# A change to a kernel

A Trainium2 kernel in Tile for eight cores. Each change is traced through the code before it is run; then its result is given, and at the end why.

## The inputs

From the reference program:

~~~python
kernel_name = 'mk_xattn_seq_d1_seqx_r4_d19f26'
~~~

The reference program's inputs, by name, type and shape, before any split over the cores:

~~~text
x: bfloat16 [32, 256, 256]
ctx_768: bfloat16 [32, 120, 192]
L0_xattn_wq1: bfloat16 [256, 1024]
L0_xattn_wk1: bfloat16 [256, 1024]
L0_xattn_wv1: bfloat16 [256, 1024]
L0_xattn_wo1: bfloat16 [1024, 256]
L0_xattn_bo1: bfloat16 [256]
L0_xattn_g1: bfloat16 [256]
L0_xattn_b1: bfloat16 [256]
L0_xattn_wq2: bfloat16 [256, 1024]
L0_xattn_wk2: bfloat16 [192, 1024]
L0_xattn_wv2: bfloat16 [192, 1024]
L0_xattn_wo2: bfloat16 [1024, 256]
L0_xattn_bo2: bfloat16 [256]
L0_xattn_g2: bfloat16 [256]
L0_xattn_b2: bfloat16 [256]
L0_xattn_w_ff1: bfloat16 [256, 2048]
L0_xattn_b_ff1: bfloat16 [2048]
L0_xattn_w_ff2: bfloat16 [1024, 256]
L0_xattn_b_ff2: bfloat16 [256]
L0_xattn_g3: bfloat16 [256]
L0_xattn_b3: bfloat16 [256]
~~~

## The kernel

This version passes the check below.

~~~python
import concourse.bass as bass
import concourse.tile as tile
from concourse import mybir
from concourse.libnrt import ArmIdentity, PhysicalAddress, get_dma_mask_from_physical, logical_to_physical_core_id
from concourse.masks import make_identity
BF = mybir.dt.bfloat16
F32 = mybir.dt.float32
I32 = mybir.dt.int32
ACT = mybir.ActivationFunctionType
ALU = mybir.AluOpType
AX = mybir.AxisListType
P = "L0_xattn_"
NB = 4
H = 16
SK2 = 120
EPS = 1e-5
SCALE = 64 ** -0.5
GROUPS = [list(range(8))]
PE = mybir.EngineType.PE
RLO, RHI = 2.0**-60, 2.0**60
ARMS = 512
def routes():
    table, incs = [], set()
    for k in range(ARMS):
        arm = ArmIdentity(k, n=ARMS)
        r = arm.logical % 8
        phys = logical_to_physical_core_id(arm.logical - r, arm.node_id_4, trn_type="TRN2")
        mask = get_dma_mask_from_physical(k % 128, phys)
        incs.add((r, bin(mask).count("1")))
        table.append((r, PhysicalAddress.from_phys(phys, node_id=arm.node_id_4), mask))
    assert len(incs) == 8, incs
    return table, sum(n for _, n in incs)
ROUTE, NSEND = routes()
def input_shard_spec():
    ax = ("core_a", "core_b", "hbm")
    return {"x": (ax, None, None), "ctx_768": (ax, None, None)}
def kernel(tc, ins, outs):
    nc = tc.nc
    x, ctxd, out = ins["x"], ins["ctx_768"], outs[0]
    W = {k[len(P):]: v for k, v in ins.items() if k.startswith(P)}
    import contextlib
    es = contextlib.ExitStack()
    with es:
        const = es.enter_context(tc.sbuf_pool(name="const", bufs=1))
        work = es.enter_context(tc.sbuf_pool(name="work", bufs=2))
        ps = es.enter_context(tc.psum_pool(name="ps", bufs=2))
        xs = const.tile([128, NB, 2, 256], BF, name="xs")
        rows = const.tile([28, 128], BF, name="rows")
        ctx = const.tile([SK2, NB, 192], BF, name="ctx")
        def load_x(b):
            nc.sync.dma_start(out=xs[:, b], in_=x[b].rearrange("(p t) d -> p t d", t=2))
        def load_w(name, kp, kc, n, eng=nc.sync):
            t = const.tile([kp, kc, n], BF, name=name)
            eng.dma_start(out=t[:], in_=W[name][:, :].rearrange("(c p) n -> p c n", p=kp))
            return t
        ident = const.tile([128, 128], BF, name="ident")
        make_identity(nc, ident[:])
        ones = const.tile([128, 1], F32, name="ones")
        nc.gpsimd.memset(ones[:], 1.0)
        mhalf = const.tile([128, 2], F32, name="mhalf")
        nc.gpsimd.memset(mhalf[:], -0.5)
        load_x(0)
        nc.sync.dma_start(out=ctx[:], in_=ctxd[:, :, :].rearrange("b s d -> s b d"))
        wkv2 = {}
        for n in ["wk2", "wv2"]:
            t = const.tile([128, 2, 1024], BF, name=n)
            nc.vector.memset(t[64:128, 1, :], 0.0)
            wkv2[n] = t
        cT = const.tile([128, 2, NB * SK2], BF, name="cT")
        nc.vector.memset(cT[64:128, 1, :], 0.0)
        def load_kv2(n):
            nc.sync.dma_start(out=wkv2[n][:, 0, :], in_=W[n][0:128, :])
            nc.sync.dma_start(out=wkv2[n][0:64, 1, :], in_=W[n][128:192, :])
        load_kv2("wk2")
        for i, n in enumerate(["g1", "b1", "g2", "b2", "g3", "b3"]):
            nc.scalar.dma_start(out=rows[2 * i : 2 * i + 2, :], in_=W[n][:].rearrange("(c p) -> c p", p=128))
        nc.scalar.dma_start(out=rows[12:28, :], in_=W["b_ff1"][:].rearrange("(c p) -> c p", p=128))
        wq1 = load_w("wq1", 128, 2, 1024)
        load_x(1)
        wk1 = load_w("wk1", 128, 2, 1024)
        wv1 = load_w("wv1", 128, 2, 1024)
        load_kv2("wv2")
        bvec = {}
        for n in ["bo1", "bo2", "b_ff2"]:
            t = const.tile([128, 256], BF, name="bc_" + n)
            nc.sync.dma_start(out=t[:], in_=W[n][:].unsqueeze(0).to_broadcast([128, 256]))
            bvec[n] = t
        load_x(2)
        load_x(3)
        wo1 = load_w("wo1", 128, 8, 256)
        wq2 = load_w("wq2", 128, 2, 1024)
        wo2 = load_w("wo2", 128, 8, 256)
        wf1 = load_w("w_ff1", 128, 2, 2048)
        wf2 = load_w("w_ff2", 128, 8, 256)
        pcol = const.tile([128, 28], F32, name="pcol")
        rall = const.tile([128, 2, NB, 8, 4], F32, name="rall")
        cnt = {"n": 0}
        def evac(o, i):
            cnt["n"] += 1
            if cnt["n"] % 3 == 0:
                nc.vector.tensor_copy(o, i)
            else:
                nc.scalar.copy(o, i)
        def mm_tile(shape, dt, name):
            return ps.tile(shape, dt, name=name, tag="mm", bufs=4)
        NV = 2
        v1 = [const.tile([128, 2, H, 65], BF, name=f"v1_{i}") for i in range(NV)]
        v2 = const.tile([SK2, NB, H, 65], BF, name="v2")
        for t in v1:
            nc.vector.memset(t[:, :, :, 64:65], 1.0)
        nc.vector.memset(v2[:, :, :, 64:65], 1.0)
        k2T = const.tile([128, 8, NB * SK2], BF, name="k2T")
        def u_pcol():
            pt = mm_tile([128, 28], BF, "pt")
            nc.tensor.transpose(pt[:], rows[:], ident[0:28, 0:28])
            nc.vector.tensor_copy(pcol[:], pt[:])
        T = {}
        def ln_stats(src, key, t):
            if (key, "st") not in T:
                nb = 4 if key[0] == "h1" else 2
                T[key, "st"] = work.tile([128, 2, 6], F32, name="st", bufs=4)
                T[key, "mv"] = work.tile([128, 2, 2], F32, name="mv", bufs=4)
                T[key, "rs"] = work.tile([128, 2], F32, name="rs", bufs=4)
                T[key, "xn"] = work.tile([128, 2, 256], BF, name="xn" + key[0], bufs=nb)
            st, mv = T[key, "st"], T[key, "mv"]
            nc.vector.bn_stats(st[:, t, :], src[:, t, :])
            nc.vector.bn_aggr(mv[:, t, :], st[:, t, :])
        def ln_apply(src, key):
            mv, rs, xn = T[key, "mv"], T[key, "rs"], T[key, "xn"]
            nc.gpsimd.tensor_scalar(rs[:], mv[:, :, 1], EPS, None, ALU.add)
            nc.gpsimd.tensor_tensor(rs[:], rs[:], mhalf[:], ALU.pow)
            for t in range(2):
                nc.gpsimd.tensor_scalar(xn[:, t, :], src[:, t, :], mv[:, t, 0:1], rs[:, t : t + 1], ALU.subtract, ALU.mult)
        def u_hT(key, gi):
            xn = T[key, "xn"]
            tr = mm_tile([128, 2, 256], BF, "trh")
            for c in range(2):
                for t in range(2):
                    nc.tensor.transpose(tr[:, c, t * 128 : (t + 1) * 128], xn[:, t, c * 128 : (c + 1) * 128], ident[:])
            hT = work.tile([128, 2, 256], BF, name="hT", bufs=4)
            for c in range(2):
                nc.vector.tensor_scalar(
                    hT[:, c, :], tr[:, c, :], pcol[:, 4 * gi + c : 4 * gi + c + 1], pcol[:, 4 * gi + 2 + c : 4 * gi + 3 + c], ALU.mult, ALU.add
                )
            T[key, "hT"] = hT
        def u_projT(w, hkey, okey, m2):
            hT = T[hkey, "hT"]
            if okey not in T:
                T[okey] = work.tile([128, 8, 256], BF, name=okey[0], bufs=2)
            o = T[okey]
            pm = mm_tile([128, 2, 256], F32, "pm")
            for mi in range(2):
                m = m2 * 2 + mi
                for c in range(2):
                    nc.tensor.matmul(pm[:, mi, :], lhsT=w[:, c, m * 128 : (m + 1) * 128], rhs=hT[:, c, :], start=c == 0, stop=c == 1)
            evac(o[:, m2 * 2 : m2 * 2 + 2, :], pm[:])
        def u_v1(b, t, hf):
            hT = T[("h1", b), "hT"]
            pm = mm_tile([128, 512], F32, "pv")
            for c in range(2):
                nc.tensor.matmul(pm[:], lhsT=hT[:, c, t * 128 : (t + 1) * 128], rhs=wv1[:, c, hf * 512 : (hf + 1) * 512], start=c == 0, stop=c == 1)
            evac(v1[b % NV][:, t, hf * 8 : hf * 8 + 8, 0:64], pm[:].rearrange("p (h d) -> p h d", d=64))
        def u_cT(c):
            n = 128 if c == 0 else 64
            tr = mm_tile([128, NB, SK2], BF, "trc")
            for b in range(NB):
                nc.tensor.transpose(tr[0:n, b, :], ctx[:, b, c * 128 : c * 128 + n], ident[0:SK2, 0:SK2])
            nc.vector.tensor_copy(cT[0:n, c, :].rearrange("p (b s) -> p b s", b=NB), tr[0:n])
        def u_k2(m):
            pm = mm_tile([128, NB * SK2], F32, "pk2")
            for c in range(2):
                nc.tensor.matmul(pm[:], lhsT=wkv2["wk2"][:, c, m * 128 : (m + 1) * 128], rhs=cT[:, c, :], start=c == 0, stop=c == 1)
            evac(k2T[:, m, :], pm[:])
        def u_v2(b, hf):
            pm = mm_tile([SK2, 512], F32, "pv2")
            for c in range(2):
                nc.tensor.matmul(
                    pm[:], lhsT=cT[:, c, b * SK2 : (b + 1) * SK2], rhs=wkv2["wv2"][:, c, hf * 512 : (hf + 1) * 512], start=c == 0, stop=c == 1
                )
            evac(v2[:, b, hf * 8 : hf * 8 + 8, 0:64], pm[:].rearrange("p (h d) -> p h d", d=64))
        def norm_pair(O, Osb, ai, b, j):
            r = rall[:, ai, b, j, :]
            nc.vector.reciprocal(r, O[:, :, 64])
            nc.vector.tensor_tensor(
                Osb[:, :, j * 128 : (j + 1) * 128].rearrange("p t (h d) -> p h t d", h=2),
                O[:, :, 0:64].rearrange("p (h t) d -> p h t d", h=2),
                r.rearrange("p (h t) -> p h t", h=2).unsqueeze(3).to_broadcast([128, 2, 2, 64]),
                ALU.mult,
            )
        def add_bias(src, n, key):
            t = work.tile([128, 2, 256], F32, name=key[0], bufs=2)
            nc.gpsimd.tensor_tensor(t[:], src, bvec[n][:].unsqueeze(1).to_broadcast([128, 2, 256]), ALU.add)
            T[key] = t
        def u_OT(okey, t):
            Osb = T[okey]
            tr = mm_tile([128, 8, 128], BF, "tro")
            for m in range(8):
                nc.tensor.transpose(tr[:, m, :], Osb[:, t, m * 128 : (m + 1) * 128], ident[:])
            OT = work.tile([128, 8, 128], BF, name="OT", bufs=3)
            T[okey, "OT", t] = OT
            nc.vector.tensor_copy(OT[:], tr[:])
        def u_oproj(okey, wo, reskey, xkey, lnkey, t):
            OT = T[okey, "OT", t]
            if xkey not in T:
                T[xkey] = work.tile([128, 2, 256], F32, name=xkey[0], bufs=4 if xkey[0] == "x2" else 2)
            pm = mm_tile([128, 256], F32, "po")
            for m in range(8):
                nc.tensor.matmul(pm[:], lhsT=OT[:, m, :], rhs=wo[:, m, :], start=m == 0, stop=m == 7)
            xo = T[xkey]
            nc.vector.tensor_tensor(xo[:, t, :], pm[:], T[reskey][:, t, :], ALU.add)
            ln_stats(xo, lnkey, t)
            if t == 1:
                ln_apply(xo, lnkey)
        def S1(b, j):
            kT, qT = T["kT", b], T["qT", b]
            S = ps.tile([128, 2, 2, 256], F32, name="S", tag="S", bufs=2)
            for kt in range(2):
                for h in range(2):
                    hp = slice(h * 64, h * 64 + 64)
                    nc.tensor.matmul(S[:, h, kt, :], lhsT=kT[hp, j, kt * 128 : (kt + 1) * 128], rhs=qT[hp, j, :], start=True, stop=True)
            PT = work.tile([128, 2, 2, 256], BF, name="PT", bufs=4)
            nc.scalar.activation(PT[:], S[:], ACT.Exp, scale=SCALE)
            return PT
        def exact_rows(S, ncol, n):
            mx = work.tile([128, 2], F32, name="mx", bufs=2)
            nc.vector.tensor_reduce(mx[:, 0:ncol], S, AX.X, ALU.max)
            nc.vector.tensor_scalar(mx[:, 0:ncol], mx[:, 0:ncol], -SCALE, None, ALU.mult)
            Pq = work.tile([128, 2, 256], BF, name="Pq", bufs=2)
            for i in range(ncol):
                nc.scalar.activation(Pq[:, i, 0:n], S[:, i, :], ACT.Exp, bias=mx[:, i : i + 1], scale=SCALE)
            return Pq
        def S1_exact(b, j):
            kT, qT = T["kT", b], T["qT", b]
            PT = work.tile([128, 2, 2, 256], BF, name="PT", bufs=4)
            for h in range(2):
                hp = slice(h * 64, h * 64 + 64)
                S = ps.tile([128, 2, 2, 256], F32, name="S", tag="S", bufs=2)
                for qt in range(2):
                    nc.tensor.matmul(S[:, 0, qt, :], lhsT=qT[hp, j, qt * 128 : (qt + 1) * 128], rhs=kT[hp, j, :], start=True, stop=True)
                Pq = exact_rows(S[:, 0], 2, 256)
                tr = mm_tile([128, 2, 256], BF, "trp")
                for qt in range(2):
                    for kt in range(2):
                        nc.tensor.transpose(tr[:, kt, qt * 128 : (qt + 1) * 128], Pq[:, qt, kt * 128 : (kt + 1) * 128], ident[:])
                nc.vector.tensor_copy(PT[:, h], tr[:])
            return PT
        def S2_exact(b, j2):
            qT = T["q2T", b]
            PT = work.tile([128, 2, 2, 256], BF, name="PT", bufs=4)
            for jj in range(2):
                j = j2 * 2 + jj
                for h in range(2):
                    hp = slice(h * 64, h * 64 + 64)
                    S = ps.tile([128, 2, 2, 256], F32, name="S", tag="S", bufs=2)
                    for qt in range(2):
                        nc.tensor.matmul(
                            S[:, 0, qt, 0:SK2],
                            lhsT=qT[hp, j, qt * 128 : (qt + 1) * 128],
                            rhs=k2T[hp, j, b * SK2 : (b + 1) * SK2],
                            start=True,
                            stop=True,
                        )
                    Pq = exact_rows(S[:, 0, :, 0:SK2], 2, SK2)
                    tr = mm_tile([128, 2, 256], BF, "trp")
                    for qt in range(2):
                        nc.tensor.transpose(tr[0:SK2, 0, qt * 128 : (qt + 1) * 128], Pq[:, qt, 0:SK2], ident[:])
                    nc.vector.tensor_copy(PT[0:SK2, h, jj, :], tr[0:SK2, 0, :])
            return PT
        def AV1(b, j, PT):
            if ("O1", b) not in T:
                T["O1", b] = work.tile([128, 2, 1024], BF, name="Osb", bufs=3)
            v = v1[b % NV]
            O = mm_tile([128, 4, 65], F32, "O")
            for h in range(2):
                for qt in range(2):
                    for kt in range(2):
                        nc.tensor.matmul(
                            O[:, h * 2 + qt, :], lhsT=PT[:, h, kt, qt * 128 : (qt + 1) * 128], rhs=v[:, kt, 2 * j + h, :], start=kt == 0, stop=kt == 1
                        )
            norm_pair(O, T["O1", b], 0, b, j)
        def S2(b, j2):
            qT = T["q2T", b]
            S = ps.tile([128, 2, 2, 256], F32, name="S", tag="S", bufs=2)
            for jj in range(2):
                j = j2 * 2 + jj
                for h in range(2):
                    hp = slice(h * 64, h * 64 + 64)
                    nc.tensor.matmul(S[0:SK2, h, jj, :], lhsT=k2T[hp, j, b * SK2 : (b + 1) * SK2], rhs=qT[hp, j, :], start=True, stop=True)
            PT = work.tile([128, 2, 2, 256], BF, name="PT", bufs=4)
            nc.scalar.activation(PT[0:SK2], S[0:SK2], ACT.Exp, scale=SCALE)
            return PT
        def AV2(b, j, PT):
            if ("O2", b) not in T:
                T["O2", b] = work.tile([128, 2, 1024], BF, name="Osb", bufs=3)
            O = mm_tile([128, 4, 65], F32, "O")
            for h in range(2):
                for qt in range(2):
                    nc.tensor.matmul(
                        O[:, h * 2 + qt, :], lhsT=PT[0:SK2, h, j % 2, qt * 128 : (qt + 1) * 128], rhs=v2[:, b, 2 * j + h, :], start=True, stop=True
                    )
            norm_pair(O, T["O2", b], 1, b, j)
        def u_ff1(b, m):
            hT = T[("h3", b), "hT"]
            if ("at", b) not in T:
                T["at", b] = work.tile([128, 8, 256], BF, name="at", bufs=2)
                add_bias(T["x2", b][:], "b_ff2", ("res3", b))
            at = T["at", b]
            pm = mm_tile([128, 2, 256], F32, "pf")
            for gi in (1, 0):
                for c in range(2):
                    nc.tensor.matmul(
                        pm[:, gi, :], lhsT=wf1[:, c, gi * 1024 + m * 128 : gi * 1024 + (m + 1) * 128], rhs=hT[:, c, :], start=c == 0, stop=c == 1
                    )
            ge = work.tile([128, 256], BF, name="ge", bufs=3)
            nc.scalar.activation(ge[:], pm[:, 1, :], ACT.Gelu, bias=pcol[:, 20 + m : 21 + m])
            nc.vector.scalar_tensor_tensor(at[:, m, :], pm[:, 0, :], pcol[:, 12 + m : 13 + m], ge[:], ALU.add, ALU.mult)
        def u_ff2(b, t):
            at = T["at", b]
            if ("y", b) not in T:
                T["y", b] = work.tile([128, 512], BF, name="y", bufs=4)
            pm = mm_tile([128, 256], F32, "py")
            for m in range(8):
                nc.tensor.matmul(pm[:], lhsT=at[:, m, t * 128 : (t + 1) * 128], rhs=wf2[:, m, :], start=m == 0, stop=m == 7)
            nc.vector.tensor_tensor(T["y", b][:, t * 256 : (t + 1) * 256], pm[:], T["res3", b][:, t, :], ALU.add)
        NG = 2
        Gs = [const.tile([128, 8, 512], BF, name=f"G{i}") for i in range(NG)]
        def send(b, pieces=((0, 512),)):
            G = Gs[b % NG]
            for lo, hi in pieces:
                with tc.collective(replica_groups=GROUPS, shared_outs=[G[:]], sems=1, alternate_barrier_sems=True) as cc:
                    (recv,) = cc.sems
                    for arm in tc.SwitchCoreId([mybir.EngineType.Pool], n=ARMS):
                        r, dst, mask = ROUTE[int(arm)]
                        cc.remote_dma(
                            G[:, r, lo:hi], T["y", b][:, lo:hi], remote_sem=recv, pid=dst.pnc, routing_id=dst.rid, dma_engine_mask=mask
                        )
                        if r == 0:
                            cc.wait_inc(recv, NSEND, acquire=[G[:]])
                o = out[:, :, :].rearrange("(r b) (p t) d -> b p r (t d)", b=NB, t=2)[b]
                nc.sync.dma_start(out=o[:, :, lo:hi], in_=G[:, :, lo:hi])
        flag = const.tile([1, 1], I32, name="flag")
        fmine = const.tile([128, 1], F32, name="fmine")
        fall = const.tile([128, 8, 1], F32, name="fall")
        def u_flag():
            r = rall[:].rearrange("p a b j c -> p (a b j c)")
            ok = work.tile([128, 256], F32, name="ok", bufs=1)
            nc.vector.tensor_scalar(ok[:], r, RLO, None, ALU.is_ge)
            nc.vector.scalar_tensor_tensor(ok[:], r, RHI, ok[:], ALU.is_le, ALU.mult)
            nc.vector.tensor_reduce(fmine[:], ok[:], AX.X, ALU.min)
            with tc.collective(replica_groups=GROUPS, shared_outs=[fall[:]], sems=1) as cc:
                (recv,) = cc.sems
                inc = cc.remote_dma_broadcast_einops(fall[:], fmine[:], remote_sem=recv, repeat="R p f -> S p R f")
                cc.wait_inc(recv, inc, acquire=[fall[:]])
        def u_flag2():
            fm = work.tile([128, 1], F32, name="fm", bufs=1)
            nc.vector.tensor_reduce(fm[:], fall[:, :, 0], AX.X, ALU.min)
            pm = mm_tile([1, 1], F32, "pflag")
            nc.tensor.matmul(pm[:], lhsT=fm[:], rhs=ones[:], start=True, stop=True)
            nc.vector.tensor_scalar(flag[:], pm[:], -1.0, 128.0, ALU.mult, ALU.add)
        def exact_again():
            T.clear()
            cnt["n"] = 0
            for b in range(NB):
                ln1(b)
                for f in L_h1(b) + L_q(b) + L_k(b) + L_v(b):
                    f()
                for j in range(8):
                    AV1(b, j, S1_exact(b, j))
                for f in L_proj1(b) + L_q2(b):
                    f()
                for j2 in range(4):
                    PT = S2_exact(b, j2)
                    AV2(b, 2 * j2, PT)
                    AV2(b, 2 * j2 + 1, PT)
                for f in L_proj2(b) + L_ff(b)[:-1]:
                    f()
                G = Gs[b % NG]
                with tc.collective(replica_groups=GROUPS, shared_outs=[G[:]], sems=1) as cc:
                    (recv,) = cc.sems
                    inc = cc.remote_dma_broadcast_einops(G[:], T["y", b][:], remote_sem=recv, repeat="R p f -> S p R f")
                    cc.wait_inc(recv, inc, acquire=[G[:]])
                nc.sync.dma_start(out=out[:, :, :].rearrange("(r b) (p t) d -> b p r (t d)", b=NB, t=2)[b], in_=G[:])
        def ln1(b):
            for t in range(2):
                ln_stats(xs[:, b], ("h1", b), t)
            ln_apply(xs[:, b], ("h1", b))
        def L_h1(b):
            return [lambda: u_hT(("h1", b), 0)]
        def L_q(b):
            return [lambda m=m: u_projT(wq1, ("h1", b), ("qT", b), m) for m in range(4)]
        def L_k(b):
            return [lambda m=m: u_projT(wk1, ("h1", b), ("kT", b), m) for m in range(4)]
        def L_v(b):
            return [lambda t=t, hf=hf: u_v1(b, t, hf) for t in range(2) for hf in range(2)]
        def L_proj1(b):
            r = [lambda: add_bias(xs[:, b], "bo1", ("res1", b))]
            for t in range(2):
                r.append(lambda t=t: u_OT(("O1", b), t))
            for t in range(2):
                r.append(lambda t=t: u_oproj(("O1", b), wo1, ("res1", b), ("x1", b), ("h2", b), t))
            r.append(lambda: add_bias(T["x1", b][:], "bo2", ("res2", b)))
            return r
        def L_q2(b):
            return [lambda: u_hT(("h2", b), 1)] + [lambda m=m: u_projT(wq2, ("h2", b), ("q2T", b), m) for m in range(4)]
        def L_proj2(b):
            r = []
            for t in range(2):
                r.append(lambda t=t: u_OT(("O2", b), t))
            for t in range(2):
                r.append(lambda t=t: u_oproj(("O2", b), wo2, ("res2", b), ("x2", b), ("h3", b), t))
            return r
        def L_ff(b):
            return (
                [lambda: u_hT(("h3", b), 2)]
                + [lambda m=m: u_ff1(b, m) for m in range(8)]
                + [lambda t=t: u_ff2(b, t) for t in range(2)]
                + [lambda: send(b)]
            )
        K2 = [lambda m=m: u_k2(m) for m in range(8)]
        V2 = [lambda b=b, hf=hf: u_v2(b, hf) for b in range(NB) for hf in range(2)]
        seq = [(1, 0), (1, 1), (2, 0), (1, 2), (2, 1), (1, 3), (2, 2), (2, 3)]
        steps = []
        for a, b in seq:
            for g in range(4 if a == 1 else 2):
                steps.append((a, b, g))
        D = {i: [] for i in range(len(steps) + 1)}
        P1 = [L_proj1(b) for b in range(NB)]
        P2 = [L_proj2(b) for b in range(NB)]
        F = [L_ff(b) for b in range(NB)]
        H1 = [L_h1(b) for b in range(NB)]
        H2 = [L_q2(b)[0:1] for b in range(NB)]
        Q2 = [L_q2(b)[1:] for b in range(NB)]
        H3 = [F[b][0:1] for b in range(NB)]
        D[0] = K2[4:6] + L_q(1)
        D[1] = L_k(1)
        D[2] = L_v(1)
        D[3] = K2[6:8] + V2[0:2]
        D[4] = V2[2:6]
        D[5] = P1[0][0:3] + V2[6:8] + P1[0][3:] + H1[2]
        D[6] = L_q(2) + H2[0]
        D[7] = L_k(2)[0:1] + Q2[0]
        D[8] = L_k(2)[1:] + H1[3]
        D[9] = P1[1][0:3] + L_v(2)[0:2] + P1[1][3:]
        D[10] = L_v(2)[2:]+ L_q(3)[0:2]
        D[11] = L_q(3)[2:] + H2[1]
        D[12] = L_k(3)[0:1] + Q2[1]
        D[13] = L_k(3)[1:]
        D[14] = L_v(3)
        D[15] = P1[2][0:3] + P2[0][0:2] + P1[2][3:]
        D[16] = P2[0][2:4]
        D[17] = H2[2] + P2[1][0:1] + Q2[2]
        D[18] = P2[1][1:2]
        D[19] = P2[1][2:3]
        D[20] = P2[1][3:4] + H3[0]
        D[21] = P1[3]
        D[22] = F[0][9:]
        D[23] = P2[2]
        D[24] = H3[1]
        BLK = {22: F[0][1:7] + H2[3] + F[0][7:9] + Q2[3]}
        if True:
            for t in range(2):
                ln_stats(xs[:, 0], ("h1", 0), t)
            ln_apply(xs[:, 0], ("h1", 0))
            ln1(1)
            u_cT(0)
            u_cT(1)
            u_pcol()
            for f in K2[0:2] + H1[0] + K2[2:4] + L_q(0) + L_k(0)[0:3] + H1[1] + L_k(0)[3:]:
                f()
            for f in L_v(0):
                f()
            ln1(2)
            ln1(3)
            for t in Gs:
                nc.gpsimd.memset(t[:], 0.0)
            prev = []
            for i in range(len(steps) + 1):
                for f in BLK.get(i, []):
                    f()
                cur = []
                if i < len(steps):
                    a, b, g = steps[i]
                    for k in range(2):
                        jt = g * 2 + k
                        if a == 1:
                            PT = S1(b, jt)
                            cur.append((1, b, jt, PT))
                        else:
                            PT = S2(b, jt)
                            cur += [(2, b, 2 * jt, PT), (2, b, 2 * jt + 1, PT)]
                d = list(D[i])
                if not prev:
                    for f in d:
                        f()
                n = len(prev)
                for k, (a, b, j, PT) in enumerate(prev):
                    lo, hi = k * len(d) // n, (k + 1) * len(d) // n
                    for f in d[lo:hi]:
                        f()
                    (AV1 if a == 1 else AV2)(b, j, PT)
                prev = cur
            u_flag()
            for f in F[1][1:5] + P2[3][0:2] + F[1][5:7] + P2[3][2:] + H3[2] + F[1][7:10] + H3[3] + F[1][10:] + F[2][1:] + [u_flag2] + F[3][1:]:
                f()
            bad = nc.values_load(flag[0:1, 0:1], min_val=0, max_val=128)
            with tc.If(bad > 0):
                exact_again()
~~~

## The check

Each version is built for the chip and then run in the instruction-level simulator with its race detector on. The run must end, and the outputs must be finite and agree with the reference within bounds. A version can fail by a data race, a semaphore race, a deadlock, NaN or inf, wrong values, a read of memory that it has not written, or a refusal by the build. The simulator fills memory that was never written with NaN and refuses most reads of bytes that still belong to an earlier tile. Tile gives a tile its slot at its first write; tiles of one tag take their slots in the order in which the code first writes them, while other ready work may be reordered; a deadlock over slots is found when the kernel is built.

## Change 1, to the kernel above

~~~diff
--- before.py
+++ after.py
@@ -17,7 +17,9 @@
 SCALE = 64 ** -0.5
 GROUPS = [list(range(8))]
 PE = mybir.EngineType.PE
-RLO, RHI = 2.0**-60, 2.0**60
+SHIFT = -32.0
+RLO, RHI = 2.0**-100, 2.0**100
+WARM = 18
 ARMS = 512
 def routes():
     table, incs = [], set()
@@ -45,41 +47,56 @@
         work = es.enter_context(tc.sbuf_pool(name="work", bufs=2))
         ps = es.enter_context(tc.psum_pool(name="ps", bufs=2))
         xs = const.tile([128, NB, 2, 256], BF, name="xs")
-        rows = const.tile([28, 128], BF, name="rows")
+        rowsA = const.tile([4, 128], BF, name="rowsA")
+        rowsB = const.tile([24, 128], BF, name="rowsB")
         ctx = const.tile([SK2, NB, 192], BF, name="ctx")
+        wkv2_t = const.tile([128, 4096], BF, name="wkv2")
+        wqk1_t = const.tile([128, 4096], BF, name="wqk1")
+        def half(t, i):
+            return t[:, i * 2048 : (i + 1) * 2048].rearrange("p (c n) -> p c n", c=2)
+        wkv2 = {"wk2": half(wkv2_t, 0), "wv2": half(wkv2_t, 1)}
+        wq1, wk1 = half(wqk1_t, 0), half(wqk1_t, 1)
+        Gs = [t[:].rearrange("p (r f) -> p r f", r=8) for t in (wkv2_t, wqk1_t)]
         def load_x(b):
             nc.sync.dma_start(out=xs[:, b], in_=x[b].rearrange("(p t) d -> p t d", t=2))
-        def load_w(name, kp, kc, n, eng=nc.sync):
+        def load_to(dst, name, kp):
+            nc.sync.dma_start(out=dst, in_=W[name][:, :].rearrange("(c p) n -> p c n", p=kp))
+        def load_w(name, kp, kc, n):
             t = const.tile([kp, kc, n], BF, name=name)
-            eng.dma_start(out=t[:], in_=W[name][:, :].rearrange("(c p) n -> p c n", p=kp))
+            load_to(t[:], name, kp)
             return t
+        def load_qk1():
+            load_to(wq1, "wq1", 128)
+            load_to(wk1, "wk1", 128)
+        wz = const.tile([128, 256], BF, name="wz")
+        nc.vector.memset(wz[:], 0.0)
         ident = const.tile([128, 128], BF, name="ident")
         make_identity(nc, ident[:])
+        mhalf = const.tile([128, 2], F32, name="mhalf")
+        nc.gpsimd.memset(mhalf[:], -0.5)
         ones = const.tile([128, 1], F32, name="ones")
         nc.gpsimd.memset(ones[:], 1.0)
-        mhalf = const.tile([128, 2], F32, name="mhalf")
-        nc.gpsimd.memset(mhalf[:], -0.5)
+        shift = const.tile([128, 1], F32, name="shift")
+        nc.gpsimd.memset(shift[:], SHIFT)
         load_x(0)
-        nc.sync.dma_start(out=ctx[:], in_=ctxd[:, :, :].rearrange("b s d -> s b d"))
-        wkv2 = {}
-        for n in ["wk2", "wv2"]:
-            t = const.tile([128, 2, 1024], BF, name=n)
-            nc.vector.memset(t[64:128, 1, :], 0.0)
-            wkv2[n] = t
+        nc.scalar.dma_start(out=ctx[:], in_=ctxd[:, :, :].rearrange("b s d -> s b d"))
+        for i, n in enumerate(["g1", "b1"]):
+            nc.scalar.dma_start(out=rowsA[2 * i : 2 * i + 2, :], in_=W[n][:].rearrange("(c p) -> c p", p=128))
+        nc.vector.memset(wkv2["wk2"][64:128, 1, :], 0.0)
         cT = const.tile([128, 2, NB * SK2], BF, name="cT")
         nc.vector.memset(cT[64:128, 1, :], 0.0)
         def load_kv2(n):
             nc.sync.dma_start(out=wkv2[n][:, 0, :], in_=W[n][0:128, :])
             nc.sync.dma_start(out=wkv2[n][0:64, 1, :], in_=W[n][128:192, :])
         load_kv2("wk2")
-        for i, n in enumerate(["g1", "b1", "g2", "b2", "g3", "b3"]):
-            nc.scalar.dma_start(out=rows[2 * i : 2 * i + 2, :], in_=W[n][:].rearrange("(c p) -> c p", p=128))
-        nc.scalar.dma_start(out=rows[12:28, :], in_=W["b_ff1"][:].rearrange("(c p) -> c p", p=128))
-        wq1 = load_w("wq1", 128, 2, 1024)
+        load_to(wq1, "wq1", 128)
+        load_to(wk1, "wk1", 128)
         load_x(1)
-        wk1 = load_w("wk1", 128, 2, 1024)
         wv1 = load_w("wv1", 128, 2, 1024)
         load_kv2("wv2")
+        for i, n in enumerate(["g2", "b2", "g3", "b3"]):
+            nc.sync.dma_start(out=rowsB[2 * i : 2 * i + 2, :], in_=W[n][:].rearrange("(c p) -> c p", p=128))
+        nc.sync.dma_start(out=rowsB[8:24, :], in_=W["b_ff1"][:].rearrange("(c p) -> c p", p=128))
         bvec = {}
         for n in ["bo1", "bo2", "b_ff2"]:
             t = const.tile([128, 256], BF, name="bc_" + n)
@@ -92,7 +109,10 @@
         wo2 = load_w("wo2", 128, 8, 256)
         wf1 = load_w("w_ff1", 128, 2, 2048)
         wf2 = load_w("w_ff2", 128, 8, 256)
-        pcol = const.tile([128, 28], F32, name="pcol")
+        pcolA = const.tile([128, 4], F32, name="pcolA")
+        pcolB = const.tile([128, 24], F32, name="pcolB")
+        def pc(i):
+            return pcolA[:, i : i + 1] if i < 4 else pcolB[:, i - 4 : i - 3]
         rall = const.tile([128, 2, NB, 8, 4], F32, name="rall")
         cnt = {"n": 0}
         def evac(o, i):
@@ -110,10 +130,16 @@
             nc.vector.memset(t[:, :, :, 64:65], 1.0)
         nc.vector.memset(v2[:, :, :, 64:65], 1.0)
         k2T = const.tile([128, 8, NB * SK2], BF, name="k2T")
-        def u_pcol():
-            pt = mm_tile([128, 28], BF, "pt")
-            nc.tensor.transpose(pt[:], rows[:], ident[0:28, 0:28])
-            nc.vector.tensor_copy(pcol[:], pt[:])
+        nc.vector.memset(wkv2["wv2"][64:128, 1, :], 0.0)
+        def u_warm():
+            pw = mm_tile([128, 2, 256], F32, "pw")
+            for k in range(WARM):
+                nc.tensor.matmul(pw[:, k % 2, :], lhsT=wz[:, 0:128], rhs=wz[:], start=True, stop=True)
+        def u_pcol(k):
+            r, n = (rowsA, 4) if k == 0 else (rowsB, 24)
+            pt = mm_tile([128, n], BF, "pt")
+            nc.tensor.transpose(pt[:], r[:], ident[0:n, 0:n])
+            nc.vector.tensor_copy(pcolA[:] if k == 0 else pcolB[:], pt[:])
         T = {}
         def ln_stats(src, key, t):
             if (key, "st") not in T:
@@ -130,7 +156,8 @@
             nc.gpsimd.tensor_scalar(rs[:], mv[:, :, 1], EPS, None, ALU.add)
             nc.gpsimd.tensor_tensor(rs[:], rs[:], mhalf[:], ALU.pow)
             for t in range(2):
-                nc.gpsimd.tensor_scalar(xn[:, t, :], src[:, t, :], mv[:, t, 0:1], rs[:, t : t + 1], ALU.subtract, ALU.mult)
+                eng = nc.vector if t == 1 or key == ("h1", 0) else nc.gpsimd
+                eng.tensor_scalar(xn[:, t, :], src[:, t, :], mv[:, t, 0:1], rs[:, t : t + 1], ALU.subtract, ALU.mult)
         def u_hT(key, gi):
             xn = T[key, "xn"]
             tr = mm_tile([128, 2, 256], BF, "trh")
@@ -140,7 +167,7 @@
             hT = work.tile([128, 2, 256], BF, name="hT", bufs=4)
             for c in range(2):
                 nc.vector.tensor_scalar(
-                    hT[:, c, :], tr[:, c, :], pcol[:, 4 * gi + c : 4 * gi + c + 1], pcol[:, 4 * gi + 2 + c : 4 * gi + 3 + c], ALU.mult, ALU.add
+                    hT[:, c, :], tr[:, c, :], pc(4 * gi + c), pc(4 * gi + 2 + c), ALU.mult, ALU.add
                 )
             T[key, "hT"] = hT
         def u_projT(w, hkey, okey, m2):
@@ -219,7 +246,7 @@
                     hp = slice(h * 64, h * 64 + 64)
                     nc.tensor.matmul(S[:, h, kt, :], lhsT=kT[hp, j, kt * 128 : (kt + 1) * 128], rhs=qT[hp, j, :], start=True, stop=True)
             PT = work.tile([128, 2, 2, 256], BF, name="PT", bufs=4)
-            nc.scalar.activation(PT[:], S[:], ACT.Exp, scale=SCALE)
+            nc.scalar.activation(PT[:], S[:], ACT.Exp, bias=shift[:], scale=SCALE)
             return PT
         def exact_rows(S, ncol, n):
             mx = work.tile([128, 2], F32, name="mx", bufs=2)
@@ -287,7 +314,7 @@
                     hp = slice(h * 64, h * 64 + 64)
                     nc.tensor.matmul(S[0:SK2, h, jj, :], lhsT=k2T[hp, j, b * SK2 : (b + 1) * SK2], rhs=qT[hp, j, :], start=True, stop=True)
             PT = work.tile([128, 2, 2, 256], BF, name="PT", bufs=4)
-            nc.scalar.activation(PT[0:SK2], S[0:SK2], ACT.Exp, scale=SCALE)
+            nc.scalar.activation(PT[0:SK2], S[0:SK2], ACT.Exp, bias=shift[0:SK2], scale=SCALE)
             return PT
         def AV2(b, j, PT):
             if ("O2", b) not in T:
@@ -312,8 +339,8 @@
                         pm[:, gi, :], lhsT=wf1[:, c, gi * 1024 + m * 128 : gi * 1024 + (m + 1) * 128], rhs=hT[:, c, :], start=c == 0, stop=c == 1
                     )
             ge = work.tile([128, 256], BF, name="ge", bufs=3)
-            nc.scalar.activation(ge[:], pm[:, 1, :], ACT.Gelu, bias=pcol[:, 20 + m : 21 + m])
-            nc.vector.scalar_tensor_tensor(at[:, m, :], pm[:, 0, :], pcol[:, 12 + m : 13 + m], ge[:], ALU.add, ALU.mult)
+            nc.scalar.activation(ge[:], pm[:, 1, :], ACT.Gelu, bias=pc(20 + m))
+            nc.vector.scalar_tensor_tensor(at[:, m, :], pm[:, 0, :], pc(12 + m), ge[:], ALU.add, ALU.mult)
         def u_ff2(b, t):
             at = T["at", b]
             if ("y", b) not in T:
@@ -322,21 +349,17 @@
             for m in range(8):
                 nc.tensor.matmul(pm[:], lhsT=at[:, m, t * 128 : (t + 1) * 128], rhs=wf2[:, m, :], start=m == 0, stop=m == 7)
             nc.vector.tensor_tensor(T["y", b][:, t * 256 : (t + 1) * 256], pm[:], T["res3", b][:, t, :], ALU.add)
-        NG = 2
-        Gs = [const.tile([128, 8, 512], BF, name=f"G{i}") for i in range(NG)]
         def send(b, pieces=((0, 512),)):
-            G = Gs[b % NG]
+            G, y = Gs[b % 2], T["y", b]
+            o = out[:, :, :].rearrange("(r b) (p t) d -> b p r (t d)", b=NB, t=2)[b]
             for lo, hi in pieces:
-                with tc.collective(replica_groups=GROUPS, shared_outs=[G[:]], sems=1, alternate_barrier_sems=True) as cc:
+                with tc.collective(replica_groups=GROUPS, shared_outs=[G[:, :, lo:hi]], sems=1, alternate_barrier_sems=True) as cc:
                     (recv,) = cc.sems
                     for arm in tc.SwitchCoreId([mybir.EngineType.Pool], n=ARMS):
                         r, dst, mask = ROUTE[int(arm)]
-                        cc.remote_dma(
-                            G[:, r, lo:hi], T["y", b][:, lo:hi], remote_sem=recv, pid=dst.pnc, routing_id=dst.rid, dma_engine_mask=mask
-                        )
+                        cc.remote_dma(G[:, r, lo:hi], y[:, lo:hi], remote_sem=recv, pid=dst.pnc, routing_id=dst.rid, dma_engine_mask=mask)
                         if r == 0:
-                            cc.wait_inc(recv, NSEND, acquire=[G[:]])
-                o = out[:, :, :].rearrange("(r b) (p t) d -> b p r (t d)", b=NB, t=2)[b]
+                            cc.wait_inc(recv, NSEND, acquire=[G[:, :, lo:hi]])
                 nc.sync.dma_start(out=o[:, :, lo:hi], in_=G[:, :, lo:hi])
         flag = const.tile([1, 1], I32, name="flag")
         fmine = const.tile([128, 1], F32, name="fmine")
@@ -359,6 +382,7 @@
             nc.vector.tensor_scalar(flag[:], pm[:], -1.0, 128.0, ALU.mult, ALU.add)
         def exact_again():
             T.clear()
+            load_qk1()
             cnt["n"] = 0
             for b in range(NB):
                 ln1(b)
@@ -374,12 +398,12 @@
                     AV2(b, 2 * j2 + 1, PT)
                 for f in L_proj2(b) + L_ff(b)[:-1]:
                     f()
-                G = Gs[b % NG]
-                with tc.collective(replica_groups=GROUPS, shared_outs=[G[:]], sems=1) as cc:
+                G = Gs[0]
+                with tc.collective(replica_groups=GROUPS, shared_outs=[G], sems=1) as cc:
                     (recv,) = cc.sems
-                    inc = cc.remote_dma_broadcast_einops(G[:], T["y", b][:], remote_sem=recv, repeat="R p f -> S p R f")
-                    cc.wait_inc(recv, inc, acquire=[G[:]])
-                nc.sync.dma_start(out=out[:, :, :].rearrange("(r b) (p t) d -> b p r (t d)", b=NB, t=2)[b], in_=G[:])
+                    inc = cc.remote_dma_broadcast_einops(G, T["y", b][:], remote_sem=recv, repeat="R p f -> S p R f")
+                    cc.wait_inc(recv, inc, acquire=[G])
+                nc.sync.dma_start(out=out[:, :, :].rearrange("(r b) (p t) d -> b p r (t d)", b=NB, t=2)[b], in_=G)
         def ln1(b):
             for t in range(2):
                 ln_stats(xs[:, b], ("h1", b), t)
@@ -414,7 +438,7 @@
                 [lambda: u_hT(("h3", b), 2)]
                 + [lambda m=m: u_ff1(b, m) for m in range(8)]
                 + [lambda t=t: u_ff2(b, t) for t in range(2)]
-                + [lambda: send(b)]
+                + [lambda: send(b, ((0, 512),) if b < NB - 1 else ((0, 256), (256, 512)))]
             )
         K2 = [lambda m=m: u_k2(m) for m in range(8)]
         V2 = [lambda b=b, hf=hf: u_v2(b, hf) for b in range(NB) for hf in range(2)]
@@ -435,7 +459,7 @@
         D[1] = L_k(1)
         D[2] = L_v(1)
         D[3] = K2[6:8] + V2[0:2]
-        D[4] = V2[2:6]
+        D[4] = [lambda: u_pcol(1)] + V2[2:6]
         D[5] = P1[0][0:3] + V2[6:8] + P1[0][3:] + H1[2]
         D[6] = L_q(2) + H2[0]
         D[7] = L_k(2)[0:1] + Q2[0]
@@ -461,18 +485,17 @@
             for t in range(2):
                 ln_stats(xs[:, 0], ("h1", 0), t)
             ln_apply(xs[:, 0], ("h1", 0))
-            ln1(1)
+            u_warm()
             u_cT(0)
             u_cT(1)
-            u_pcol()
-            for f in K2[0:2] + H1[0] + K2[2:4] + L_q(0) + L_k(0)[0:3] + H1[1] + L_k(0)[3:]:
+            u_pcol(0)
+            for f in K2[0:2] + H1[0] + K2[2:4]:
                 f()
-            for f in L_v(0):
+            ln1(1)
+            for f in L_q(0) + L_k(0)[0:3] + H1[1] + L_k(0)[3:] + L_v(0):
                 f()
             ln1(2)
             ln1(3)
-            for t in Gs:
-                nc.gpsimd.memset(t[:], 0.0)
             prev = []
             for i in range(len(steps) + 1):
                 for f in BLK.get(i, []):
~~~

### Trace

1. Hunks in order.
- Constants: `SHIFT`, wider `RLO, RHI`, `WARM`.
- Buffers: `rows` splits into `rowsA` [4,128] and `rowsB` [24,128]. `wkv2_t` and `wqk1_t` (each 128 x 4096 bf16, 8 KiB a partition) hold wk2/wv2 and wq1/wk1, and `Gs` are views of the same bytes.
- Loads: ctx and g1/b1 go on the scalar queue, the other rows on sync. The memset of the wv2 tail moves later. `wz` and `shift` are new.
- `pcol` splits into `pcolA`/`pcolB`, read through `pc(i)`. `u_warm` takes an "mm" bank.
- `ln_apply` moves some work to VectorE.
- Exp gains a bias in `S1` and `S2`.
- `send` uses sliced `shared_outs`/`acquire`; b=3 goes in two pieces.
- `exact_again` reloads wq1/wk1 and always uses `Gs[0]`.
- Order: `ln1(1)` moves later, `u_pcol(1)` goes into D[4], the memsets of G are gone.

2. Views. `half(t, 0)` is columns 0:2048 as [128,2,1024]; `half(t, 1)` is 2048:4096. G is 8 x 512 = 4096 columns. Partitions stay in dim 0 and every later step stays in the row, as the Trainium skill's SBUF page requires. Space falls: four 4 KiB weights plus two 8 KiB G tiles become two 8 KiB tiles. Uses such as `w[:, c, m * 128 : (m + 1) * 128]` and `G[:, r, lo:hi]` index APs, with the same shapes as before.

3. Who writes the G bytes now that `nc.gpsimd.memset(t[:], 0.0)` is gone? `load_kv2` writes [:,0,:] and [0:64,1,:] of each half of `wkv2_t`, and the two memsets write [64:128,1,:]. `load_to` fills both halves of `wqk1_t`. All 4096 columns are thus written on 128 partitions. This matters because each route targets `arm.logical - r`, the group's first core, and only `r == 0` waits. The other seven cores copy out whatever G holds: zeros before, finite weights now. Since the passing version left zeros there in the ordinary path, those copies did not decide its agreement, and the bytes are not NaN.

4. Can a remote write reach a weight still being read? The last reads of wk2 are K2[6:8] in D[3], and of wv2 V2[6:8] in D[5]. `send(0)` comes in D[22] with F[0][9:]. The last reads of wq1 are `L_q(3)[2:]` in D[11], and of wk1 `L_k(3)[1:]` in D[13]; `send(1)` comes after the step loop. Each send declares its target in `shared_outs=[G[:, :, lo:hi]]`, on the same tile as the weight view, so the local PE reads are recorded accessors that precede the ready signal. The overlap is closed by that declaration.

5. The two pieces of b=3. Piece (0,256) writes G[:, r, 0:256], waits with `acquire=[G[:, :, 0:256]]`, then copies those columns out. Piece (256,512) touches the other columns. Both follow the out copy of `send(1)`, which reads all of `Gs[1]`. y columns 0:256 come from `u_ff2` t=0 and 256:512 from t=1, both earlier in program order. Each piece still has 128 outer rows, and `NSEND` counts mask bits rather than bytes, so halving the row does not alter that count.

6. Do barrier semaphores collide? Sends now number five: 0, 1, 2, 3a, 3b. With alternation, 3b shares parity with 2. Before, equal parity meant equal G buffer, so readiness also followed the earlier copy-out; 3b uses `Gs[1]` while send 2 uses `Gs[0]`, so that data link is gone. If readiness is raised in Pool order, 3b's ready follows passing the barrier of 3a. That requires every core to be ready for 3a, hence past barrier 2, so two semaphores suffice. On the leader, `cc.wait_inc(recv, NSEND, ...)` for 3a likewise precedes 3b. The code placing ready signals is not printed, so this remains the residual risk.

7. `exact_again`. `load_qk1()` overwrites `wqk1_t` after both out copies of b=3 have it as source, a tracked write after read, and the leader's waits cover the incoming writes. Then `Gs[0]` serves four broadcasts in turn, each after the preceding out copy. wk2 and wv2 are destroyed, but the path contains no `u_k2` or `u_v2` call; it reads k2T and v2, which persist. wv1 has its own tile. The reloaded wq1/wk1 are therefore sufficient.

8. pcol indices. `u_pcol(0)` transposes 4 rows into g1, b1. rowsB holds g2, b2, g3, b3 in rows 0 to 7 and b_ff1 in 8 to 23. `pc(4)` is pcolB column 0; `pc(12+m)` is 8+m; `pc(20+m)` is 16+m, at most 23. The first pcolB reader is `H2[0]` in D[6], after `u_pcol(1)` in D[4]. H1[2] in D[5] reads only pcolA. Names and order agree.

9. Exp shift. exp(0.125·s − 32) of a zero score is about 2^-46, a normal bf16 value. The factor cancels between O and its column 64. The reciprocal then sits near 2^46 divided by the key count, which the old RHI of 2^60 would nearly crowd and 2^100 admits. At a row sum of 2^-100, terms lost under 2^-126 are 2^-26 relative. Overflow makes r zero, fails `is_ge` and takes the exact path. `shift[0:SK2]` is a [120,1] fp32 operand on the same start partition as S, a legal per-partition bias.

10. Warm-up and slots. `pw` is 2 x 256 fp32, one 2 KiB bank. 18 matmuls alternate halves with start=True and stop=True; `wz` is memset first; nobody reads pw, and its slot frees after the last write. A later trc takes another slot. `ln1(1)` now precedes H1[1], which reads its xn. With four slots each for st, mv, rs and xnh1, keys h1 0 to 3 fit, in the same order as before. No cycle forms.

11. `ln_apply` on VectorE: `tensor_scalar` with two [128,1] fp32 scalars, sharing a dtype as the Trainium skill's scalar-operand rule requires. rs comes from Pool, and Tile places the cross-engine wait.

12. Weighing. No certain fault appears in any hunk. The riskiest new access is the remote write into bytes that were weights, closed by `shared_outs=[G[:, :, lo:hi]]` over the same tile; next is the same-parity barrier of 2/3b, closed only under Pool order. The forecast is a pass, with a semaphore race as the leading alternative.

Verdict before the run: it passes the check (chance of passing: 70 in 100).

### Result

The version passed the check.

## Why change 1 passed

A near version produced NaN or inf:

~~~text
concourse.bass_interp.WorkerFailure: Worker process crashed during simulation: 1 (exit code 1), 2 (exit code 1), 3 (exit code 1), 4 (exit code 1), 5 (exit code 1), 6 (exit code 1), 7 (exit code 1), 8 (exit code 1)
Worker 1 raised bass_rust.NonfiniteError: dt.float32@S_336_set:[[1024, 128], [1, 1024]]_acted has 54566 nonfinite elements, 41.63055419921875%
(The other workers' errors are in this exception's `raised`, and on stderr.)
~~~

From that version to this one (the hunks that bear on the fault; 11 others are left out):

~~~diff
--- before.py
+++ after.py
@@ -18,5 +18,7 @@
 GROUPS = [list(range(8))]
 PE = mybir.EngineType.PE
-RLO, RHI = 2.0**-60, 2.0**60
+SHIFT = -32.0
+RLO, RHI = 2.0**-100, 2.0**100
+WARM = 18
 ARMS = 512
 def routes():
@@ -46,25 +48,40 @@
         ps = es.enter_context(tc.psum_pool(name="ps", bufs=2))
         xs = const.tile([128, NB, 2, 256], BF, name="xs")
-        rows = const.tile([28, 128], BF, name="rows")
+        rowsA = const.tile([4, 128], BF, name="rowsA")
+        rowsB = const.tile([24, 128], BF, name="rowsB")
         ctx = const.tile([SK2, NB, 192], BF, name="ctx")
+        wkv2_t = const.tile([128, 4096], BF, name="wkv2")
+        wqk1_t = const.tile([128, 4096], BF, name="wqk1")
+        def half(t, i):
+            return t[:, i * 2048 : (i + 1) * 2048].rearrange("p (c n) -> p c n", c=2)
+        wkv2 = {"wk2": half(wkv2_t, 0), "wv2": half(wkv2_t, 1)}
+        wq1, wk1 = half(wqk1_t, 0), half(wqk1_t, 1)
+        Gs = [t[:].rearrange("p (r f) -> p r f", r=8) for t in (wkv2_t, wqk1_t)]
         def load_x(b):
             nc.sync.dma_start(out=xs[:, b], in_=x[b].rearrange("(p t) d -> p t d", t=2))
-        def load_w(name, kp, kc, n, eng=nc.sync):
+        def load_to(dst, name, kp):
+            nc.sync.dma_start(out=dst, in_=W[name][:, :].rearrange("(c p) n -> p c n", p=kp))
+        def load_w(name, kp, kc, n):
             t = const.tile([kp, kc, n], BF, name=name)
-            eng.dma_start(out=t[:], in_=W[name][:, :].rearrange("(c p) n -> p c n", p=kp))
+            load_to(t[:], name, kp)
             return t
+        def load_qk1():
+            load_to(wq1, "wq1", 128)
+            load_to(wk1, "wk1", 128)
+        wz = const.tile([128, 256], BF, name="wz")
+        nc.vector.memset(wz[:], 0.0)
         ident = const.tile([128, 128], BF, name="ident")
         make_identity(nc, ident[:])
+        mhalf = const.tile([128, 2], F32, name="mhalf")
+        nc.gpsimd.memset(mhalf[:], -0.5)
         ones = const.tile([128, 1], F32, name="ones")
         nc.gpsimd.memset(ones[:], 1.0)
-        mhalf = const.tile([128, 2], F32, name="mhalf")
-        nc.gpsimd.memset(mhalf[:], -0.5)
+        shift = const.tile([128, 1], F32, name="shift")
+        nc.gpsimd.memset(shift[:], SHIFT)
         load_x(0)
-        nc.sync.dma_start(out=ctx[:], in_=ctxd[:, :, :].rearrange("b s d -> s b d"))
-        wkv2 = {}
-        for n in ["wk2", "wv2"]:
-            t = const.tile([128, 2, 1024], BF, name=n)
-            nc.vector.memset(t[64:128, 1, :], 0.0)
-            wkv2[n] = t
+        nc.scalar.dma_start(out=ctx[:], in_=ctxd[:, :, :].rearrange("b s d -> s b d"))
+        for i, n in enumerate(["g1", "b1"]):
+            nc.scalar.dma_start(out=rowsA[2 * i : 2 * i + 2, :], in_=W[n][:].rearrange("(c p) -> c p", p=128))
+        nc.vector.memset(wkv2["wk2"][64:128, 1, :], 0.0)
         cT = const.tile([128, 2, NB * SK2], BF, name="cT")
         nc.vector.memset(cT[64:128, 1, :], 0.0)
@@ -220,5 +247,5 @@
                     nc.tensor.matmul(S[:, h, kt, :], lhsT=kT[hp, j, kt * 128 : (kt + 1) * 128], rhs=qT[hp, j, :], start=True, stop=True)
             PT = work.tile([128, 2, 2, 256], BF, name="PT", bufs=4)
-            nc.scalar.activation(PT[:], S[:], ACT.Exp, scale=SCALE*400)
+            nc.scalar.activation(PT[:], S[:], ACT.Exp, bias=shift[:], scale=SCALE)
             return PT
         def exact_rows(S, ncol, n):
@@ -288,5 +315,5 @@
                     nc.tensor.matmul(S[0:SK2, h, jj, :], lhsT=k2T[hp, j, b * SK2 : (b + 1) * SK2], rhs=qT[hp, j, :], start=True, stop=True)
             PT = work.tile([128, 2, 2, 256], BF, name="PT", bufs=4)
-            nc.scalar.activation(PT[0:SK2], S[0:SK2], ACT.Exp, scale=SCALE*400)
+            nc.scalar.activation(PT[0:SK2], S[0:SK2], ACT.Exp, bias=shift[0:SK2], scale=SCALE)
             return PT
         def AV2(b, j, PT):
@@ -323,19 +350,15 @@
                 nc.tensor.matmul(pm[:], lhsT=at[:, m, t * 128 : (t + 1) * 128], rhs=wf2[:, m, :], start=m == 0, stop=m == 7)
             nc.vector.tensor_tensor(T["y", b][:, t * 256 : (t + 1) * 256], pm[:], T["res3", b][:, t, :], ALU.add)
-        NG = 2
-        Gs = [const.tile([128, 8, 512], BF, name=f"G{i}") for i in range(NG)]
         def send(b, pieces=((0, 512),)):
-            G = Gs[b % NG]
+            G, y = Gs[b % 2], T["y", b]
+            o = out[:, :, :].rearrange("(r b) (p t) d -> b p r (t d)", b=NB, t=2)[b]
             for lo, hi in pieces:
-                with tc.collective(replica_groups=GROUPS, shared_outs=[G[:]], sems=1, alternate_barrier_sems=True) as cc:
+                with tc.collective(replica_groups=GROUPS, shared_outs=[G[:, :, lo:hi]], sems=1, alternate_barrier_sems=True) as cc:
                     (recv,) = cc.sems
                     for arm in tc.SwitchCoreId([mybir.EngineType.Pool], n=ARMS):
                         r, dst, mask = ROUTE[int(arm)]
-                        cc.remote_dma(
-                            G[:, r, lo:hi], T["y", b][:, lo:hi], remote_sem=recv, pid=dst.pnc, routing_id=dst.rid, dma_engine_mask=mask
-                        )
+                        cc.remote_dma(G[:, r, lo:hi], y[:, lo:hi], remote_sem=recv, pid=dst.pnc, routing_id=dst.rid, dma_engine_mask=mask)
                         if r == 0:
-                            cc.wait_inc(recv, NSEND, acquire=[G[:]])
-                o = out[:, :, :].rearrange("(r b) (p t) d -> b p r (t d)", b=NB, t=2)[b]
+                            cc.wait_inc(recv, NSEND, acquire=[G[:, :, lo:hi]])
                 nc.sync.dma_start(out=o[:, :, lo:hi], in_=G[:, :, lo:hi])
         flag = const.tile([1, 1], I32, name="flag")
~~~

The most fragile place is the exponential without a row maximum. `S1` keeps it finite with `nc.scalar.activation(PT[:], S[:], ACT.Exp, bias=shift[:], scale=SCALE)`, and `S2` does the same on `[0:SK2]`. SCALE is 0.125 and `SHIFT` is -32, so fp32 overflow (exponent above about 88.7) needs a raw score above about 966.

The near version wrote `scale=SCALE*400`, a factor of 50 with no bias, so a raw score above about 1.77 overflows. Its message names `S_336`, shape 128 by 1024, with 54566 of 131072 values nonfinite, which is 41.63 per cent. All 128 partitions point to `S1`, since `S2` acts on 120. The raised error stops the run at the activation, before the `rall` test can choose `exact_again`. That a nonfinite activation result is refused comes from the message; the overflow arithmetic comes from the code. The passing kernel had plain `scale=SCALE` there.

The other risk is remote data landing in former weights. `shared_outs=[G[:, :, lo:hi]]` names bytes of the same tile as the weight views, so their local reads come first.

The trace in hindsight. The forecast was right; step 9 decided it, and step 4 closed the reuse of the weight bytes.

Step 6 says "`cc.wait_inc(recv, NSEND, ...)` for 3a likewise precedes 3b"; without block_collective=True the call itself only declares a count and holds no engine. Step 6's Pool-order argument was a guess about unprinted code.

Step 9 is false at "takes the exact path" for the check: the near version stopped at the activation. "would nearly crowd" is also false: 2^46/256 is 2^38, 22 binades under 2^60.

The pass shows no race reported for pieces 3a and 3b. It settles nothing about the chip, and `exact_again` on overflow is not run.

To carry over. When a softmax skips the row maximum, compute the raw score at which scale and bias overflow fp32, because this simulator stops at the nonfinite activation before a later fallback test can act.
